# A change to a kernel

A Trainium2 kernel in raw Bass. Each change is traced through the code before it is run; then its result is given, and at the end why.

## The inputs

From the reference program:

~~~python
kernel_name = 'mk_recurrent_d1_jaxref_r8_6f15f0'
~~~

The reference program's inputs, by name, type and shape:

~~~text
L0_attn_x: float32 [2, 1024, 256]
L0_attn_Wq: float32 [2048, 256]
L0_attn_Wk: float32 [512, 256]
L0_attn_Wv: float32 [512, 256]
L0_attn_Wo: float32 [256, 2048]
L0_attn_qn_w: float32 [128]
L0_attn_kn_w: float32 [128]
L0_ffn_in_gamma: float32 [256]
L0_ffn_in_beta: float32 [256]
L0_ffn_agg_w: float32 [256, 256]
L0_ffn_agg_b: float32 [256]
L0_ffn_pn_gamma: float32 [256]
L0_ffn_pn_beta: float32 [256]
L0_ffn_d1_w: float32 [256, 1024]
L0_ffn_d1_b: float32 [1024]
L0_ffn_d2_w: float32 [1024, 256]
L0_ffn_d2_b: float32 [256]
L0_ffn_bc_w: float32 [256, 256]
L0_ffn_bc_b: float32 [256]
L0_ffn_gate_w: float32 [256, 256]
L0_ffn_gate_b: float32 [256]
L0_ffn_out_gamma: float32 [256]
L0_ffn_out_beta: float32 [256]
~~~

## The kernel

This version passes the check below. Parts that the changes do not touch are left out, as marked.

~~~python
import concourse.bass as bass
from concourse import mybir
from contextlib import ExitStack
F32 = mybir.dt.float32
F32R = mybir.dt.float32r
BF16 = mybir.dt.bfloat16
ALU = mybir.AluOpType
ACT = mybir.ActivationFunctionType
AX = mybir.AxisListType
BATCH, T, D = 2, 1024, 256
HEADS, KV, DH = 16, 4, 128
G = HEADS // KV
WINDOW = 64
HID, K_STEPS = 1024, 4
TILES = BATCH * T // 128
STEPS = TILES * KV
DC = D // 128
HC = HID // 128
# ... lines 19 to 27 stand in the diff
            return ctx.enter_context(nc.sbuf_tensor(name, shape, dt))
        def pb(name, shape=(128, 512)):
            return ctx.enter_context(nc.psum_tensor(name, list(shape), F32))
        def sem(name):
            return ctx.enter_context(nc.semaphore(name))
        Wq = sb("Wq", [128, 2, KV, DC, 512], F32R)
        Wk = sb("Wk", [128, 2, DC, 512], F32R)
        Wv = sb("Wv", [128, 2, DC, 512], F32R)
        Wo = sb("Wo", [128, 2, HEADS, D], F32R)
# ... lines 37 to 44 stand in the diff
        prob = [store[:, 512 * k:512 * k + 512] for k in (6, 7)]
        cosq, sinq, cosk, sink = (sb(f"rope{k}", [128, TPB, DH]) for k in range(4))
        bc128 = sb("bc128", [128, 2 * D + 2 * DH])
        out_gamma, out_beta = bc128[:, 0:D], bc128[:, D:2 * D]
        maskt = sb("maskt", [128, 4, 2, 128], BF16)
        identf = sb("identf", [128, 128])
        identb = sb("identb", [128, 128], BF16)
        neghalf, eps_x, eps_n, eps_r = (sb(n, [128, 4]) for n in ("neghalf", "eps_x", "eps_n", "eps_r"))
# ... lines 53 to 72 stand in the diff
        xT = [sb(f"xT{k}", [128, 2, DC, 128], F32R) for k in (0, 1)]
# ... lines 74 to 83 stand in the diff
        junkk = sb("junkk", [128, 512], BF16)
        lst = sb("lst", [128, 6])
        lmv = sb("lmv", [128, 2])
        lve = sb("lve", [128, 1])
        lrs = sb("lrs", [128, 1])
# ... lines 89 to 98 left out
        nb = [sb(f"nb{k}", [128, 4]) for k in (0, 1)]
        rsum = [sb(f"rsum{k}", [128, 4]) for k in (0, 1)]
# ... lines 101 to 115 stand in the diff
        l_vup = [sem("l_vup0"), sem("l_vup1")]
# ... lines 117 to 123 stand in the diff
            sem(n) for n in ("a_xhi", "a_qT", "a_ssq", "a_kss", "a_vhi", "a_kT", "a_pt", "a_exp", "a_ct",
                             "a_gate", "a_silu"))
        d_lst, d_lmv, d_xn, d_xlo, d_rope, d_krope, d_kadd, d_vlo, d_r2, d_mx, d_nb, d_pt, d_ct, d_rinv = (
            sem(n) for n in ("d_lst", "d_lmv", "d_xn", "d_xlo", "d_rope", "d_krope", "d_kadd", "d_vlo", "d_r2", "d_mx",
                             "d_nb", "d_pt", "d_ct", "d_rinv"))
        d_gu, d_gst, d_gmv, d_g1, d_g2, d_gg, d_out = (
            sem(n) for n in ("d_gu", "d_gst", "d_gmv", "d_g1", "d_g2", "d_gg", "d_out"))
# ... lines 131 to 149 stand in the diff
        def tile_exists(n):
            return not isinstance(n, int) or 0 <= n < TILES
        def later(n, least=1):
            return not isinstance(n, int) or n >= least
        def wait(eng, s, n):
            if later(n):
                eng.wait_ge(s, n)
        def program(engine, slot):
# ... lines 158 to 161 left out
                    slot(i, k, 8 * i + k)
            for k in range(8 + 8):
# ... lines 164 to 192 stand in the diff
                if j == 0 and tile_exists(n) and (not own or n + 2 < TILES):
                    sp.wait_ge(d_xn, n + 1)
# ... lines 195 to 197 left out
                if j == 2 and tile_exists(n):
                    sp.wait_ge(d_vlo, n + 1)
                    wait(sp, pe_C, 4 * n - 4)
# ... lines 201 to 210 left out
                if j == 3 and tile_exists(n):
                    if later(n, 2):
                        sp.wait_ge(st_out[par], 16 * i)
# ... lines 214 to 216 left out
            for par in (0, 1):
                sp.wait_ge(l_vup[par], 16 * PAIRS)
# ... lines 219 to 255 stand in the diff
                    last = nc.tensor.transpose(TR[1][:, 128 * c:128 * c + 128], xn[par][:, 128 * c:128 * c + 128],
                                               identf[:, :])
                last.then_inc(pe_xT, 1)
            def product(dst, par, w, start):
                for c in range(DC):
                    for p, q in ((0, 0), (0, 1), (1, 0)):
                        last = nc.tensor.matmul(dst, xT[par][:, p, c, :], w[:, q, c, :],
# ... lines 263 to 270 stand in the diff
                first = isinstance(i, int) and i == 0
                if exists(s, 2):
                    t = s - 2
                    pe.wait_ge(p_add, t + 1)
                    if j == 0:
                        wait(pe, d_pt, t - 1)
                    if j in (1, 2):
                        wait(pe, a_qT, t)
# ... lines 279 to 285 left out
                if j == 2 and tile_exists(n):
                    pe.wait_ge(p_k, n + 1)
                    wait(pe, d_pt, 4 * n - 1)
                    for h in range(KV):
                        last = nc.tensor.transpose(TR[1][:, 128 * h:128 * h + 128], kt1[:, 128 * h:128 * h + 128],
                                                   identf[:, :])
                    last.then_inc(pe_kT, 1)
                if exists(s, 5):
                    t = s - 5
                    jt, pt = (k - 5) % 4, ((k - 5) // 4) % 2
                    pe.wait_ge(d_ct, t + 1)
# ... lines 297 to 303 stand in the diff
                                                    cT[(k - 5) % 2][:, p, h, :, :].rearrange("p u t -> p (u t)"),
                                                    Wo[:, q, G * jt + h, :],
                                                    start=(jt == 0 and h == 0 and p + q == 0),
                                                    stop=(jt == KV - 1 and h == G - 1 and p == 1))
                    last.then_inc(pe_O, 1)
                if exists(s, 2):
                    t = s - 2
                    jt, pt = (k - 2) % 4, ((k - 2) // 4) % 2
# ... lines 312 to 336 left out
                if exists(s, 3):
# ... lines 338 to 345 left out
                    if j in (1, 3):
                        wait(pe, d_pt, t)
                    for c in range(4):
                        last = nc.tensor.transpose(TR[tr[1]][:, 128 * c:128 * c + 128],
                                                   prob[(k - 3) % 2][:, 128 * c:128 * c + 128], identf[:, :])
# ... lines 351 to 357 stand in the diff
                    else:
                        pe.wait_ge(a_ssq, s)
                    product(PA[(par + Q_P[j]) % 2][:, :], par, Wq[:, :, j], True)
# ... lines 361 to 377 stand in the diff
                        nc.tensor.matmul(dst, gb_sel[:, :], gb_part[:, :], start=True, stop=False)
                        product(dst, par, Wg, False)
# ... lines 380 to 382 left out
                if exists(s, 3):
                    t = s - 3
                    jt, pt = (k - 3) % 4, ((k - 3) // 4) % 2
# ... lines 386 to 390 left out
                    for u in range(2):
                        V = (Vb, Va)[u][pt]
                        for p, q in ((0, 0), (0, 1), (1, 0)):
                            last = nc.tensor.matmul(
# ... lines 395 to 397 left out
                    last.then_inc(pe_C, 1)
            program(nc.tensor, slot)
# ... lines 400 to 422 stand in the diff
                    act.wait_ge(pe_xT, n + 1)
                    x_hi(n, par)
                if exists(s, 2):
                    t = s - 2
                    act.wait_ge(pe_T, t + 1)
                    wait(act, pe_S, t - 1)
                    nc.scalar.activation(qT[k % 2], TR[1 if j == 3 else 0][:, :], ACT.Identity).then_inc(a_qT, 1)
                if j == 2 and tile_exists(n):
                    act.wait_ge(pe_kT, n + 1)
# ... lines 432 to 443 stand in the diff
                    wait(act, pe_O, t - 1)
                    nc.scalar.activation(cT[k % 2][:, 0].rearrange("p h u t -> p u h t"),
                                         CT[:, :].rearrange("p (u h t) -> p u h t", u=2, h=G),
                                         ACT.Identity).then_inc(a_ct, 1)
                if exists(s, 1):
                    t = s - 1
                    jt, pt = (k - 1) % 4, ((k - 1) // 4) % 2
# ... lines 451 to 453 left out
                    for h in range(G):
                        last = nc.scalar.activation(junk[:, 128 * h:128 * h + 128],
                                                    PA[(pt + Q_P[jt]) % 2][:, 128 * h:128 * h + 128], ACT.Square,
                                                    accum_out=ss[(k - 1) % 2][:, h:h + 1])
                    last.then_inc(a_ssq, 1)
                if j == 1 and tile_exists(n):
                    act.wait_ge(d_krope, n + 1)
                    wait(act, p_kve, n)
                    wait(act, a_kss, n)
                    for h in range(KV):
                        last = nc.scalar.activation(junkk[:, 128 * h:128 * h + 128],
# ... lines 465 to 470 stand in the diff
                    nc.scalar.activation(gth[:, :], PA[(par + Q_G) % 2][:, 0:D], ACT.Tanh, scale=0.5).then_inc(a_gate, 1)
                if exists(s, 3):
                    t = s - 3
                    act.wait_ge(pe_X, t + 1)
                    wait(act, pe_C, t - 1)
                    nc.scalar.activation(pT[(k - 3) % 2][:, 0],
                                         TR[0 if j >= 2 else 1][:, :].rearrange("p (a u c) -> p a u c", a=2, u=2),
                                         ACT.Identity).then_inc(a_pt, 1)
# ... lines 479 to 494 left out
        def _(pool):
            def rsqrt(dst, tmp, src, eps, s_tmp, n_tmp, s_dst):
                p, w = tmp.shape[0], tmp.shape[-1]
                nc.gpsimd.tensor_tensor(tmp, src, eps[0:p, 0:w], ALU.add).then_inc(s_tmp, 1)
                pool.wait_ge(s_tmp, n_tmp)
                nc.gpsimd.tensor_tensor(dst, tmp, neghalf[0:p, 0:w], ALU.pow).then_inc(s_dst, 1)
            nc.gpsimd.memset(eps_x[:, :], EPS_X)
            nc.gpsimd.memset(eps_n[:, :], EPS_N)
            nc.gpsimd.memset(eps_r[:, :], DH * EPS_R)
            nc.gpsimd.memset(neghalf[:, :], -0.5).then_inc(p_init, 1)
# ... lines 505 to 520 stand in the diff
                    t = s - 3
                    pool.wait_ge(d_rinv, t + 1)
                    p3 = prob[(k - 3) % 2].rearrange("p (c n) -> p c n", c=4)
                    nc.gpsimd.tensor_tensor(p3, p3, rinv[(k - 3) % 2][:, :].unsqueeze(2).to_broadcast([128, 4, 128]),
                                            ALU.mult).then_inc(p_norm, 1)
# ... lines 526 to 557 left out
        def _(dve):
            chain = [0]
            def link(ins):
                chain[0] += 1
                ins.then_inc(f_link, 1)
# ... lines 563 to 570 stand in the diff
                                        xT[par][:, 0, :, :].bitcast(F32), ALU.subtract).then_inc(d_xlo, 1)
            def x_stats(n, par):
                nc.vector.bn_stats(lst[:, :], xt[par][:, :]).then_inc(d_lst, 1)
                dve.wait_ge(l_x[0], 16)
                dve.wait_ge(d_lst, n)
                nc.vector.bn_aggr(lmv[:, :], lst[:, :]).then_inc(d_lmv, 1)
            def x_norm(n, par):
                dve.wait_ge(p_lrs, n + 1)
# ... lines 579 to 667 stand in the diff
                nc.vector.tensor_tensor(dst_c.rearrange("p (h d) -> p h d", h=4),
                                        bank.rearrange("p (h d) -> p h d", h=4), c, ALU.mult)
# ... lines 670 to 672 left out
            def slot(i, k, s):
# ... lines 674 to 697 left out
                if j == 1 and tile_exists(n):
                    dve.wait_ge(pe_pa, JOBS * n + Q_K + 1)
                    wait(dve, pe_kT, n)
                    rotate(kt1[:, :], kt2[:, :], PA[(par + Q_K) % 2][:, :], cosk, sink, (i % 4) * 2 + par)\
                        .then_inc(d_krope, 1)
                if exists(s, 4):
                    t = s - 4
                    dve.wait_ge(a_ct, t + 1)
                    nc.vector.tensor_tensor(cT[k % 2][:, 1].rearrange("p h u t -> p u h t"),
# ... lines 707 to 716 stand in the diff
                    wait(dve, a_exp, t - 1)
                    nc.vector.tensor_reduce(nmx[k % 2][:, :], SC[k % 2][:, :].rearrange("p (c n) -> p c n", c=4), AX.X,
                                            ALU.max, negate=True).then_inc(d_mx, 1)
# ... lines 720 to 725 stand in the diff
                        for u in range(2):
                            last = nc.vector.tensor_copy(r2[k % 2][64 * hh:64 * hh + 64, :, u],
                                                         rq[k % 2][64 * u:64 * u + 64, hh::2])
                    last.then_inc(d_r2, 1)
# ... lines 730 to 774 left out
def kernel(**inputs):
# ... lines 776 to 782 left out
    def col(v):
        return v.reshape(-1, 128).T
    arrays = {
# ... lines 786 to 791 left out
        "aggw": parts(a["f_agg_w"]),
        "d1w": parts(a["f_d1_w"]),
# ... lines 794 to 801 stand in the diff
    inv = np.float32(1.0) / np.float32(10000.0) ** (np.arange(0, DH, 2, dtype=np.float32) / np.float32(DH))
    ang = np.arange(T, dtype=np.float32)[:, None] * inv[None, :].astype(np.float32)
    cos, sin = np.cos(ang), np.sin(ang)
    rope = np.stack([np.concatenate([cos, cos], 1), np.concatenate([-sin, sin], 1)])
# ... lines 806 to 808 left out
    before = (key >= 64) & (key >= tok + 64)
    same = (key < 64) & (key <= tok)
# ... lines 811 to 821 stand in the diff
    out = nc.dram_tensor("out", (BATCH, T, D), F32, kind="ExternalOutput").ap()
    build(nc, out=out, **aps)
    return run(nc, [arrays], core_ids=[0]).results[0]["out"]
~~~

## The check

Each version is built for the chip and then run in the instruction-level simulator with its race detector on. The run must end, and the outputs must be finite and agree with the reference within bounds. A version can fail by a data race, a semaphore race, a deadlock, NaN or inf, wrong values, a read of memory that it has not written, or a refusal by the build. The simulator fills memory that was never written with NaN and refuses most reads of bytes that still belong to an earlier tile.

## Change 1, to the kernel above

~~~diff
--- before.py
+++ after.py
@@ -19,9 +19,8 @@
 TPB = T // 128
 PAIRS = TILES // 2
 EPS_X, EPS_N, EPS_R = 1e-5, 1e-6, 1e-6
-CH = 1024
 Q_P, Q_K, Q_V, Q_G, JOBS = (0, 2, 4, 6), 1, 3, 5, 7
-def build(nc, x, wq, wk, wv, wo, gw, aggw, d1w, d2w, bcw, cols, rows2, rows128, gbrow, rope, masks, sels, out):
+def build(nc, x, wq, wk, wv, wo, gw, aggw, d1w, d2w, bcw, cols, bcrow, rows128, gbrow, rope, masks, ident, out):
     ctx = ExitStack()
     with ctx:
         def sb(name, shape, dt=F32):
@@ -37,8 +36,7 @@
         Wg = sb("Wg", [128, 2, DC, D], F32R)
         gb_part = sb("gb_part", [128, D], F32R)
         gb_sel = sb("gb_sel", [128, 128], F32R)
-        store = sb("store", [128, 4 * CH])
-        stage = [store[:, CH * k:CH * k + CH] for k in range(4)]
+        store = sb("store", [128, 4 * 1024])
         t1 = [store[:, 512 * k:512 * k + 512] for k in (0, 1)]
         t2 = [store[:, 512 * k:512 * k + 512] for k in (2, 3)]
         qT = [store[:, 512 * k:512 * k + 512] for k in (4, 5)]
@@ -53,20 +51,20 @@
         hb = sb("hb", [128, BATCH, D])
         d1_s = sb("d1_s", [128, DC, HID])
         d2_s = sb("d2_s", [128, HC, D])
-        colv = sb("colv", [128, HC + 4 * DC])
-        sel2 = sb("sel2", [2, BATCH, 128])
-        fst = sb("fst", [2, 6])
-        fmv = sb("fmv", [2, 2])
-        fve = sb("fve", [2, 1])
-        frs = sb("frs", [2, 1])
-        tT = sb("tT", [128, DC, 2])
+        colv = sb("colv", [128, HC + 8 * DC])
+        mean_w = sb("mean_w", [128, 128])
+        f_cent, f_sq, f_sc, f_t, th, thb = (sb(n, [128, DC, 2]) for n in ("f_cent", "f_sq", "f_sc", "f_t", "th", "thb"))
+        fve = sb("fve", [128, 2])
+        frs = sb("frs", [128, 2])
         zz = sb("zz", [128, HC, 2])
         hT = sb("hT", [128, HC, 2])
         late = sb("late", [128, 8 * D])
         gth, gu, gz, gsl, gy, so, gg = (late[:, D * k:D * k + D] for k in range(7))
         agg_s = late[:, 0:DC * D].rearrange("p (c d) -> p c d", c=DC)
         bc_s = late[:, DC * D:2 * DC * D].rearrange("p (c d) -> p c d", c=DC)
-        fx, fy, th, thb = (late[0:2, D * k:D * k + D] for k in range(4, 8))
+        thB = late[:, 4 * D:6 * D].rearrange("p (b c t) -> p b c t", b=BATCH, c=DC)
+        gbh = late[0:64, 6 * D:7 * D].bitcast(F32R)
+        bcb = late[:, 7 * D:8 * D]
         xt = [sb(f"xt{k}", [128, D]) for k in (0, 1)]
         xr = [sb(f"xr{k}", [128, D]) for k in (0, 1)]
         xn = [sb(f"xn{k}", [128, D]) for k in (0, 1)]
@@ -74,10 +72,9 @@
         kTb = [sb(f"kT{k}", [128, KV, 192]) for k in (0, 1)]
         Va = [sb(f"Va{k}", [128, 2, 512], F32R) for k in (0, 1)]
         Vb = [sb(f"Vb{k}", [128, 2, 512], F32R) for k in (0, 1)]
-        kt1 = sb("kt1", [128, 512])
-        kt2 = sb("kt2", [128, 512])
-        gbr = kt1[0:64, 0:D]
-        aggb, d2b, bcb = kt2[0:2, 0:D], kt2[0:2, D:2 * D], kt1[0:2, D:2 * D]
+        kt = sb("kt", [128, 2 * 512])
+        kt1, kt2 = kt[:, 0:512], kt[:, 512:1024]
+        gbr = xr[0][0:64, :]
         kss = sb("kss", [128, KV])
         kr = sb("kr", [128, KV])
         kr2 = sb("kr2", [128, KV])
@@ -101,15 +98,18 @@
         rinv = [sb(f"rinv{k}", [128, 4]) for k in (0, 1)]
         pT = [sb(f"pT{k}", [128, 2, 2, 2, 128], F32R) for k in (0, 1)]
         cT = [sb(f"cT{k}", [128, 2, G, 2, 64], F32R) for k in (0, 1)]
-        gbh = cT[0][0:64, 0, 0:2].rearrange("p h u t -> p (h u t)")
         PA = [pb("pa0"), pb("pa1")]
         TR = [pb("tr0"), pb("tr1")]
         SC = [pb("sc0"), pb("sc1")]
         CT = pb("ct")
         OU = pb("ou")
-        l_stage = [sem(f"l_stage{k}") for k in range(4)]
-        l_b128, l_gb, l_sel, l_mask, l_ident, l_ffn, l_small = (
-            sem(n) for n in ("l_b128", "l_gb", "l_sel", "l_mask", "l_ident", "l_ffn", "l_small"))
+        F_MEAN, F_VAR, F_D1, F_TH = OU[:, 0:2], OU[:, 2:4], OU[:, 4:4 + 2 * HC], OU[:, 4 + 2 * HC:4 + 2 * HC + 2 * DC]
+        d1_b = colv[:, 0:HC]
+        in_gamma, in_beta, pn_gamma, pn_beta, agg_b, d2_b = (
+            colv[:, HC + DC * k:HC + DC * k + DC].unsqueeze(2).to_broadcast([128, DC, 2]) for k in range(6))
+        x_last = colv[:, HC + 6 * DC:HC + 8 * DC].rearrange("p (c b) -> p c b", b=2)
+        l_b128, l_gb, l_mask, l_ident, l_cols, l_agg, l_d1, l_d2, l_bc, l_bcb = (
+            sem(n) for n in ("l_b128", "l_gb", "l_mask", "l_ident", "l_cols", "l_agg", "l_d1", "l_d2", "l_bc", "l_bcb"))
         l_x = [sem("l_x0"), sem("l_x1")]
         l_xr = [sem("l_xr0"), sem("l_xr1")]
         l_vlow = [sem("l_vlow0"), sem("l_vlow1")]
@@ -117,7 +117,7 @@
         st_out = [sem("st_out0"), sem("st_out1")]
         a_whi, d_wlo, p_init, d_tab, d_one = (sem(n) for n in ("a_whi", "d_wlo", "p_init", "d_tab", "d_one"))
         f_dve, f_act, f_pe, f_pool = sem("f_dve"), sem("f_act"), sem("f_pe"), sem("f_pool")
-        f_link, f_mv, f_ve, f_thb = sem("f_link"), sem("f_mv"), sem("f_ve"), sem("f_thb")
+        f_link, f_ve, f_gam, f_thb = sem("f_link"), sem("f_ve"), sem("f_gam"), sem("f_thb")
         pe_xT, pe_pa, pe_T, pe_kT, pe_S, pe_X, pe_C, pe_O = (
             sem(n) for n in ("pe_xT", "pe_pa", "pe_T", "pe_kT", "pe_S", "pe_X", "pe_C", "pe_O"))
         a_xhi, a_qT, a_ssq, a_kss, a_vhi, a_kT, a_pt, a_exp, a_ct, a_gate, a_silu = (
@@ -131,19 +131,24 @@
         p_lve, p_lrs, p_add, p_sse, p_r, p_norm, p_kve, p_kr, p_k, p_gy, p_gve, p_grs, p_fin = (
             sem(n) for n in ("p_lve", "p_lrs", "p_add", "p_sse", "p_r", "p_norm", "p_kve", "p_kr",
                              "p_k", "p_gy", "p_gve", "p_grs", "p_fin"))
-        chunks = [(wk, Wk[:, 0], Wk[:, 1]), (wv, Wv[:, 0], Wv[:, 1])]
-        chunks += [(wq[:, g], Wq[:, 0, g], Wq[:, 1, g]) for g in range(KV)]
-        chunks += [(gw, Wg[:, 0], Wg[:, 1])]
-        chunks += [(wo[:, h:h + 4], Wo[:, 0, h:h + 4], Wo[:, 1, h:h + 4]) for h in range(0, HEADS, 4)]
+        quarter = [store[:, 1024 * k:1024 * k + 1024] for k in range(4)] + [kt[:, :]]
+        def wq_parts(g):
+            return wq[:, g], Wq[:, 0, g], Wq[:, 1, g]
+        def wo_parts(g):
+            return wo[:, G * g:G * g + G], Wo[:, 0, G * g:G * g + G], Wo[:, 1, G * g:G * g + G]
+        chunks = [(*wq_parts(0), quarter[0]), (wk, Wk[:, 0], Wk[:, 1], quarter[1]),
+                  (wv, Wv[:, 0], Wv[:, 1], quarter[4]),
+                  (*wq_parts(1), quarter[0]), (*wq_parts(2), quarter[1]), (*wq_parts(3), quarter[2]),
+                  (gw, Wg[:, 0], Wg[:, 1], quarter[3]),
+                  (*wo_parts(0), quarter[4]), (*wo_parts(1), quarter[0]), (*wo_parts(2), quarter[1]),
+                  (*wo_parts(3), quarter[2])]
+        W_Q, W_K, W_V, W_G, W_O = (0, 3, 4, 5), 1, 2, 6, (7, 8, 9, 10)
         NW = len(chunks)
-        NCH = NW + 2
-        def width(src):
-            n = 1
-            for a in src.shape[1:]:
-                n *= a
-            return n
-        def staged(k, like):
-            return stage[k % 4][:, 0:width(like)].rearrange("p (a b) -> p a b", b=like.shape[-1])
+        l_w = [sem(f"l_w{k}") for k in range(NW)]
+        l_cos, l_sin = sem("l_cos"), sem("l_sin")
+        def staged(k):
+            src, hi, _, place = chunks[k]
+            return place[:, 0:hi.shape[1] * hi.shape[2]].rearrange("p (a b) -> p a b", b=hi.shape[2])
         block = ctx.enter_context(nc.Block())
         def exists(s, lag=0):
             return not isinstance(s, int) or 0 <= s - lag < STEPS
@@ -164,29 +169,33 @@
                 slot(PAIRS - 1 + k // 8, k % 8, 8 * (PAIRS - 1) + k)
         @block.sync
         def _(sp):
-            sp.dma_start(fx[:, :], x[:, T - 1, :]).then_inc(l_small, 16)
-            sp.dma_start(colv[:, :], cols).then_inc(l_small, 16)
-            for k, dst in enumerate((aggb, d2b, bcb)):
-                sp.dma_start(dst, rows2[D * k:D * k + D].partition_broadcast(2)).then_inc(l_small, 16)
-            sp.dma_start(sel2[:, :, :], sels[0:2, 0:2 * 128].rearrange("p (a b) -> p a b", a=2)).then_inc(l_small, 16)
+            sp.dma_start(colv[:, :], cols).then_inc(l_cols, 16)
             sp.dma_start(xt[0][:, :], x[0, 0:128, :]).then_inc(l_x[0], 16)
+            sp.dma_start(identf[:, :], ident).then_inc(l_ident, 16)
+            sp.dma_start(agg_s[:, :, :], aggw).then_inc(l_agg, 16)
+            def load_w(k):
+                sp.dma_start(staged(k), chunks[k][0]).then_inc(l_w[k], 16)
+            sp.dma_start(d1_s[:, :, :], d1w).then_inc(l_d1, 16)
+            load_w(0)
+            sp.dma_start(d2_s[:, :, :], d2w).then_inc(l_d2, 16)
+            sp.dma_start(bc128[:, :], rows128.partition_broadcast(128)).then_inc(l_b128, 16)
+            for k, sem_r in ((0, l_cos), (1, l_sin)):
+                sp.dma_start(quarter[2 + k].rearrange("p (m d) -> p m d", d=DH), rope[:, k, :, :]).then_inc(sem_r, 16)
+            load_w(1)
             sp.dma_start(xt[1][:, :], x[0, 128:256, :]).then_inc(l_x[1], 16)
-            sp.dma_start(identf[:, :], sels[:, 256:384]).then_inc(l_ident, 16)
-            for dst, src in ((agg_s, aggw), (d1_s, d1w), (d2_s, d2w), (bc_s, bcw)):
-                sp.dma_start(dst[:, :, :], src).then_inc(l_ffn, 16)
-            sp.dma_start(bc128[:, :], rows128.partition_broadcast(128)).then_inc(l_b128, 16)
             sp.dma_start(gbr[0:1, :], gbrow).then_inc(l_gb, 16)
             sp.dma_start(gbr[32:33, :], gbrow).then_inc(l_gb, 16)
+            load_w(2)
             sp.dma_start(maskt[:, 0:2, :, :], masks).then_inc(l_mask, 16)
-            for k in range(NCH):
-                if k >= 4:
-                    sp.wait_ge(a_whi, min(k - 3, NW))
-                    sp.wait_ge(d_wlo, min(k - 3, NW))
-                if k < NW:
-                    sp.dma_start(staged(k, chunks[k][0]), chunks[k][0]).then_inc(l_stage[k % 4], 16)
+            for k, before in ((3, 0), (4, 1), (5, None), (6, None), (7, 2), (8, 3), (9, 4), (10, 5)):
+                if before is None:
+                    sp.wait_ge(d_tab, 1)
                 else:
-                    sp.dma_start(stage[k % 4].rearrange("p (m d) -> p m d", d=DH),
-                                 rope[:, k - NW, :, :]).then_inc(l_stage[k % 4], 16)
+                    sp.wait_ge(a_whi, before + 1)
+                    sp.wait_ge(d_wlo, before + 1)
+                load_w(k)
+            sp.dma_start(bc_s[:, :, :], bcw).then_inc(l_bc, 16)
+            sp.dma_start(bcb, bcrow.partition_broadcast(128)).then_inc(l_bcb, 16)
             def slot(i, k, s):
                 par, j, n = k // 4, k % 4, 2 * i + k // 4
                 own = isinstance(i, int)
@@ -219,37 +228,37 @@
                 sp.wait_ge(st_out[par], 16 * PAIRS)
         @block.tensor
         def _(pe):
-            def ffn_turn(dst, src, n_dve):
-                pe.wait_ge(f_dve, n_dve)
+            def f_mean(dst, src, ready):
+                pe.wait_ge(f_dve, ready)
                 for c in range(DC):
-                    last = nc.tensor.transpose(dst[:, 2 * c:2 * c + 2], src[:, 128 * c:128 * c + 128], identf[0:2, 0:2])
+                    last = nc.tensor.matmul(dst, mean_w[:, :], src[:, c, :], start=(c == 0), stop=(c == DC - 1))
                 last.then_inc(f_pe, 1)
-            def rows(dst, lhs, w, chunks_n, n_dve):
-                pe.wait_ge(f_dve, n_dve)
-                for c in range(chunks_n):
-                    last = nc.tensor.matmul(dst, lhs[:, c, :], w[:, c, :], start=(c == 0), stop=(c == chunks_n - 1))
+            def f_product(dst, w, src, n_in, n_out):
+                for m in range(n_out):
+                    for c in range(n_in):
+                        last = nc.tensor.matmul(dst[:, 2 * m:2 * m + 2], w[:, c, 128 * m:128 * m + 128], src[:, c, :],
+                                                start=(c == 0), stop=(c == n_in - 1))
                 last.then_inc(f_pe, 1)
-            pe.wait_ge(l_ident, 16)
-            pe.wait_ge(l_small, 16 * 6)
-            pe.wait_ge(l_ffn, 16 * 4)
-            ffn_turn(TR[0], fy, 1)
-            rows(TR[1][0:2, 0:D], tT, agg_s, DC, 2)
-            for k in range(K_STEPS):
-                ffn_turn(TR[0], fy, 3 + 3 * k)
-                pe.wait_ge(f_dve, 4 + 3 * k)
-                for m in range(HC):
+            def step_mean(k):
+                f_mean(F_MEAN, th, 5 + 4 * k)
+            def step_var(k):
+                f_mean(F_VAR, f_sq, 6 + 4 * k)
+            def step_d1(k):
+                pe.wait_ge(l_d1, 16)
+                pe.wait_ge(f_dve, 7 + 4 * k)
+                f_product(F_D1, d1_s, f_t, DC, HC)
+            def step_d2(k):
+                pe.wait_ge(l_d2, 16)
+                pe.wait_ge(f_act, k + 1)
+                f_product(F_TH, d2_s, hT, HC, DC)
+            def broadcast_rows():
+                pe.wait_ge(l_bc, 16)
+                pe.wait_ge(f_dve, 6 + 4 * K_STEPS)
+                for b in range(BATCH):
                     for c in range(DC):
-                        last = nc.tensor.matmul(SC[0][:, 2 * m:2 * m + 2], d1_s[:, c, 128 * m:128 * m + 128],
-                                                tT[:, c, :], start=(c == 0), stop=(c == DC - 1))
+                        last = nc.tensor.matmul(OU[:, D * b:D * b + D], thB[:, b, c, :], bc_s[:, c, :],
+                                                start=(c == 0), stop=(c == DC - 1))
                 last.then_inc(f_pe, 1)
-                pe.wait_ge(f_act, k + 1)
-                rows(TR[1][0:2, 0:D], hT, d2_s, HC, 5 + 3 * k)
-            ffn_turn(TR[0], th, 3 + 3 * K_STEPS)
-            rows(TR[1][0:2, 0:D], tT, bc_s, DC, 4 + 3 * K_STEPS)
-            pe.wait_ge(f_dve, 5 + 3 * K_STEPS)
-            for b in range(BATCH):
-                last = nc.tensor.matmul(SC[0][:, D * b:D * b + D], sel2[:, b, :], fy[:, :], start=True, stop=True)
-            last.then_inc(f_pe, 1)
             def x_turn(n, par):
                 pe.wait_ge(d_xn, n + 1)
                 for c in range(DC):
@@ -263,8 +272,25 @@
                                                 start=(start and c == 0 and p + q == 0),
                                                 stop=(c == DC - 1 and p == 1))
                 last.then_inc(pe_pa, 1)
-            pe.wait_ge(f_act, K_STEPS + 1)
+            pe.wait_ge(p_init, 5)
+            pe.wait_ge(l_cols, 16)
+            for c in range(DC):
+                last = nc.tensor.matmul(F_MEAN, mean_w[:, :], x_last[:, c, :], start=(c == 0), stop=(c == DC - 1))
+            last.then_inc(f_pe, 1)
+            f_mean(F_VAR, f_sq, 1)
+            f_mean(F_MEAN, th, 2)
+            f_mean(F_VAR, f_sq, 3)
+            pe.wait_ge(l_agg, 16)
+            pe.wait_ge(f_dve, 4)
+            f_product(F_TH, agg_s, f_t, DC, DC)
+            pe.wait_ge(l_ident, 16)
             x_turn(0, 0)
+            for k in range(K_STEPS):
+                step_mean(k)
+                step_var(k)
+                step_d1(k)
+                step_d2(k)
+            broadcast_rows()
             def slot(i, k, s):
                 par, j, n = k // 4, k % 4, 2 * i + k // 4
                 tr = {0: (0, 1), 1: (0, 1), 2: (0, 0), 3: (1, 0)}[j]
@@ -297,7 +323,7 @@
                     if jt == 0:
                         wait(pe, d_out, n - 1)
                     if isinstance(t, int) and t < KV:
-                        pe.wait_ge(d_wlo, 2 + KV + 1 + jt + 1)
+                        pe.wait_ge(d_wlo, W_O[jt] + 1)
                     for h in range(G):
                         for p, q in ((0, 0), (0, 1), (1, 0)):
                             last = nc.tensor.matmul(OU[:, 0:D],
@@ -351,7 +377,7 @@
                     last.then_inc(pe_X, 1)
                 if exists(s):
                     if first:
-                        pe.wait_ge(d_wlo, 2 + j + 1)
+                        pe.wait_ge(d_wlo, W_Q[j] + 1)
                     if j == 0:
                         pe.wait_ge(d_xlo, n + 1)
                         wait(pe, a_gate, n)
@@ -361,17 +387,17 @@
                 if tile_exists(n):
                     if j == 0:
                         if first:
-                            pe.wait_ge(d_wlo, 1)
+                            pe.wait_ge(d_wlo, W_K + 1)
                         wait(pe, a_ssq, 4 * n)
                         product(PA[(par + Q_K) % 2][:, :], par, Wk, True)
                     if j == 1:
                         if first:
-                            pe.wait_ge(d_wlo, 2)
+                            pe.wait_ge(d_wlo, W_V + 1)
                         pe.wait_ge(a_kss, n + 1)
                         product(PA[(par + Q_V) % 2][:, :], par, Wv, True)
                     if j == 2:
                         if first:
-                            pe.wait_ge(d_wlo, 2 + KV + 1)
+                            pe.wait_ge(d_wlo, W_G + 1)
                             pe.wait_ge(d_one, 4)
                         pe.wait_ge(d_vlo, n + 1)
                         dst = PA[(par + Q_G) % 2][:, 0:D]
@@ -400,23 +426,21 @@
         @block.scalar
         def _(act):
             def w_hi(k):
-                act.wait_ge(l_stage[k % 4], 16 * (k // 4 + 1))
-                src, hi, _ = chunks[k]
-                nc.scalar.activation(hi, staged(k, hi), ACT.Identity).then_inc(a_whi, 1)
+                act.wait_ge(l_w[k], 16)
+                nc.scalar.activation(chunks[k][1], staged(k), ACT.Identity).then_inc(a_whi, 1)
             def x_hi(n, par):
                 nc.scalar.activation(xT[par][:, 0, :, :], TR[1][:, 0:D].rearrange("p (c t) -> p c t", c=DC),
                                      ACT.Identity).then_inc(a_xhi, 1)
+            def gelu(k):
+                act.wait_ge(f_dve, 8 + 4 * k)
+                nc.scalar.activation(hT[:, :, :], zz[:, :, :], ACT.Gelu).then_inc(f_act, 1)
             done = 0
             for k in range(K_STEPS):
+                gelu(k)
                 for _ in range(3):
                     if done < NW:
                         w_hi(done)
                         done += 1
-                act.wait_ge(f_dve, 5 + 3 * k)
-                nc.scalar.activation(hT[:, :, :], zz[:, :, :], ACT.Gelu).then_inc(f_act, 1)
-            act.wait_ge(f_pe, 2 + 3 * K_STEPS + 3)
-            nc.scalar.activation(hb[:, :, :], SC[0][:, :].rearrange("p (b d) -> p b d", b=BATCH), ACT.Copy,
-                                 scale=0.5).then_inc(f_act, 1)
             def slot(i, k, s):
                 par, j, n = k // 4, k % 4, 2 * i + k // 4
                 if j == 0 and tile_exists(n):
@@ -432,12 +456,6 @@
                     src = TR[1][:, :].rearrange("p (h t) -> p h t", h=KV)
                     nc.scalar.activation(kTb[par][:, :, 0:128], src, ACT.Identity)
                     nc.scalar.activation(kTb[1 - par][:, :, 128:192], src[:, :, 64:128], ACT.Identity).then_inc(a_kT, 1)
-                if j == 2 and tile_exists(n):
-                    act.wait_ge(pe_pa, JOBS * n + Q_V + 1)
-                    wait(act, l_vlow[par], 16 * i)
-                    wait(act, l_vup[par], 16 * i)
-                    wait(act, pe_C, 4 * n - 4)
-                    nc.scalar.activation(Va[par][:, 0, :], PA[(par + Q_V) % 2][:, :], ACT.Identity).then_inc(a_vhi, 1)
                 if exists(s, 4):
                     t = s - 4
                     act.wait_ge(pe_C, t + 1)
@@ -465,6 +483,12 @@
                                                     PA[(par + Q_K) % 2][:, 128 * h:128 * h + 128], ACT.Square,
                                                     accum_out=kss[:, h:h + 1])
                     last.then_inc(a_kss, 1)
+                if j == 2 and tile_exists(n):
+                    act.wait_ge(pe_pa, JOBS * n + Q_V + 1)
+                    wait(act, l_vlow[par], 16 * i)
+                    wait(act, l_vup[par], 16 * i)
+                    wait(act, pe_C, 4 * n - 4)
+                    nc.scalar.activation(Va[par][:, 0, :], PA[(par + Q_V) % 2][:, :], ACT.Identity).then_inc(a_vhi, 1)
                 if j == 3 and tile_exists(n):
                     act.wait_ge(pe_pa, JOBS * n + Q_G + 1)
                     wait(act, d_gu, n)
@@ -505,16 +529,17 @@
             nc.gpsimd.memset(kTb[0][:, :, 128:192], 0.0).then_inc(p_init, 1)
             nc.gpsimd.memset(Vb[0][:, :, :].bitcast(F32), 0.0).then_inc(p_init, 1)
             nc.gpsimd.memset(gb_part[:, :].bitcast(F32), 0.0).then_inc(p_init, 1)
-            nc.gpsimd.memset(gb_sel[:, :].bitcast(F32), 0.0).then_inc(p_init, 1)
+            nc.gpsimd.memset(gb_sel[:, :].bitcast(F32), 0.0)
+            nc.gpsimd.memset(mean_w[:, :], 1.0 / D).then_inc(p_init, 1)
             pool.wait_ge(p_init, 5)
+            pool.wait_ge(d_lmv, 1)
+            rsqrt(lrs[:, :], lve[:, :], lmv[:, 1:2], eps_x, p_lve, 1, p_lrs)
+            for k in range(2 + K_STEPS):
+                pool.wait_ge(f_ve, k + 1)
+                nc.gpsimd.tensor_tensor(frs[:, :], fve[:, :], neghalf[:, 0:2], ALU.pow).then_inc(f_pool, 1)
             pool.wait_ge(l_mask, 16)
             nc.gpsimd.tensor_copy(maskt[:, 2:4, :, :], maskt[:, 1:2, :, :].to_broadcast([128, 2, 2, 128]))\
                 .then_inc(p_init, 1)
-            pool.wait_ge(d_lmv, 1)
-            rsqrt(lrs[:, :], lve[:, :], lmv[:, 1:2], eps_x, p_lve, 1, p_lrs)
-            for k in range(2 + K_STEPS):
-                pool.wait_ge(f_mv, k + 1)
-                rsqrt(frs[:, :], fve[:, :], fmv[:, 1:2], eps_n if k else eps_x, f_ve, k + 1, f_pool)
             def slot(i, k, s):
                 par, j, n = k // 4, k % 4, 2 * i + k // 4
                 if exists(s, 3):
@@ -563,8 +588,8 @@
                 dve.wait_ge(f_link, chain[0])
             def w_lo(k):
                 dve.wait_ge(a_whi, k + 1)
-                src, hi, lo = chunks[k]
-                nc.vector.tensor_tensor(lo, staged(k, lo), hi.bitcast(F32), ALU.subtract).then_inc(d_wlo, 1)
+                _, hi, lo, _ = chunks[k]
+                nc.vector.tensor_tensor(lo, staged(k), hi.bitcast(F32), ALU.subtract).then_inc(d_wlo, 1)
             def x_lo(n, par):
                 dve.wait_ge(a_xhi, n + 1)
                 nc.vector.tensor_tensor(xT[par][:, 1, :, :], TR[1][:, 0:D].rearrange("p (c t) -> p c t", c=DC),
@@ -579,89 +604,116 @@
                 dve.wait_ge(d_lmv, n + 1)
                 nc.vector.tensor_scalar(xn[par][:, :], xt[par][:, :], lmv[:, 0:1], lrs[:, 0:1], ALU.subtract,
                                         ALU.mult).then_inc(d_xn, 1)
+            def over_rows(v):
+                return v.unsqueeze(1).to_broadcast([128, DC, 2])
+            def f_center(src, n_pe):
+                dve.wait_ge(f_pe, n_pe)
+                link(nc.vector.tensor_tensor(f_cent[:, :, :], src, over_rows(F_MEAN), ALU.subtract))
+                nc.vector.tensor_tensor(f_sq[:, :, :], f_cent[:, :, :], f_cent[:, :, :], ALU.mult).then_inc(f_dve, 1)
+            def f_scale(dst, m, n_pe, gamma, beta, eps):
+                dve.wait_ge(f_pe, n_pe)
+                nc.vector.tensor_scalar(fve[:, :], F_VAR, eps, None, ALU.add).then_inc(f_ve, 1)
+                if gamma is None:
+                    dve.wait_ge(f_pool, m + 1)
+                    nc.vector.tensor_tensor(dst[:, :, :], f_cent[:, :, :], over_rows(frs[:, :]), ALU.mult).then_inc(f_dve, 1)
+                    return
+                nc.vector.tensor_tensor(f_sc[:, :, :], f_cent[:, :, :], gamma, ALU.mult).then_inc(f_gam, 1)
+                dve.wait_ge(f_pool, m + 1)
+                dve.wait_ge(f_gam, m)
+                link(nc.vector.tensor_tensor(f_sc[:, :, :], f_sc[:, :, :], over_rows(frs[:, :]), ALU.mult))
+                nc.vector.tensor_tensor(dst[:, :, :], f_sc[:, :, :], beta, ALU.add).then_inc(f_dve, 1)
+            def step_center(k):
+                f_center(th[:, :, :], 6 + 4 * k)
+                nc.vector.tensor_tensor(thb[:, :, :], th[:, :, :], d2_b, ALU.add).then_inc(f_thb, 1)
+            def step_scale(k):
+                f_scale(f_t, 2 + k, 7 + 4 * k, pn_gamma, pn_beta, EPS_N)
+            def step_hidden(k):
+                dve.wait_ge(f_pe, 8 + 4 * k)
+                nc.vector.tensor_tensor(zz[:, :, :], F_D1.rearrange("p (m b) -> p m b", b=2),
+                                        d1_b.unsqueeze(2).to_broadcast([128, HC, 2]), ALU.add).then_inc(f_dve, 1)
+            def step_thought(k):
+                dve.wait_ge(f_thb, k + 1)
+                dve.wait_ge(f_pe, 9 + 4 * k)
+                nc.vector.tensor_tensor(th[:, :, :], F_TH.rearrange("p (m b) -> p m b", b=2), thb[:, :, :],
+                                        ALU.add).then_inc(f_dve, 1)
+            def copy_thought():
+                dve.wait_ge(f_dve, 5 + 4 * K_STEPS)
+                nc.vector.tensor_copy(thB[:, :, :, :], th[:, :, :].rearrange("p c b -> p b c").unsqueeze(3)
+                                      .to_broadcast([128, BATCH, DC, 128])).then_inc(f_dve, 1)
+            def broadcast_half():
+                dve.wait_ge(l_bcb, 16)
+                link(nc.vector.tensor_scalar(bcb, bcb, 0.5, None, ALU.mult))
+                dve.wait_ge(f_pe, 6 + 4 * K_STEPS)
+                link(nc.vector.scalar_tensor_tensor(out=hb[:, :, :], in0=OU[:, :].rearrange("p (b d) -> p b d", b=BATCH),
+                                                    scalar=0.5, in1=bcb.unsqueeze(1).to_broadcast([128, BATCH, D]),
+                                                    op0=ALU.mult, op1=ALU.add))
+            def gate_bias():
+                dve.wait_ge(l_gb, 32)
+                dve.wait_ge(p_init, 5)
+                link(nc.vector.tensor_copy(gbh[32:33, :], gbr[32:33, :]))
+                nc.vector.tensor_copy(gb_part[0:1, :], gbr[0:1, :])
+                nc.vector.tensor_tensor(gb_part[32:33, :], gbr[32:33, :], gbh[32:33, :].bitcast(F32), ALU.subtract)
+                nc.vector.memset(gb_sel[0:1, :].bitcast(F32), 1.0)
+                nc.vector.memset(gb_sel[32:33, :].bitcast(F32), 1.0).then_inc(d_one, 3)
+            w1 = bc128[:, 2 * D:2 * D + 2 * DH]
+            def rope_weights():
+                dve.wait_ge(l_b128, 16)
+                nc.vector.tensor_scalar(w1[:, 0:DH], w1[:, 0:DH], 1.0, None, ALU.add)
+                link(nc.vector.tensor_scalar(w1[:, DH:2 * DH], w1[:, DH:2 * DH], 1.0, DH ** 0.5, ALU.add, ALU.mult))
+            def rope_table(part, q, loaded):
+                dve.wait_ge(loaded, 16)
+                w = w1[:, DH * q:DH * q + DH].rearrange("p (a d) -> p a d", a=2)
+                if part:
+                    w = w[:, ::-1, :]
+                tab = ((cosq, cosk), (sinq, sink))[part][q]
+                raw = quarter[2 + part].rearrange("p (m a d) -> p m a d", a=2, d=DH // 2)
+                return nc.vector.tensor_tensor(tab[:, :, :].rearrange("p m (a d) -> p m a d", a=2), raw,
+                                               w.unsqueeze(1).to_broadcast([128, TPB, 2, DH // 2]), ALU.mult)
+            dve.wait_ge(l_cols, 16)
+            f_center(x_last, 1)
             dve.wait_ge(l_x[0], 16)
             link(nc.vector.bn_stats(lst[:, :], xt[0][:, :]))
             nc.vector.bn_aggr(lmv[:, :], lst[:, :]).then_inc(d_lmv, 1)
+            f_scale(th, 0, 2, None, None, EPS_X)
+            x_norm(0, 0)
+            f_center(th[:, :, :], 3)
+            f_scale(f_t, 1, 4, in_gamma, in_beta, EPS_N)
             dve.wait_ge(l_ident, 16)
             nc.vector.tensor_copy(identb[:, :], identf[:, :]).then_inc(d_one, 1)
-            x_norm(0, 0)
-            norms = [0]
-            def ffn_norm(dst, src):
-                link(nc.vector.bn_stats(fst[:, :], src[:, :]))
-                norms[0] += 1
-                nc.vector.bn_aggr(fmv[:, :], fst[:, :]).then_inc(f_mv, 1)
-                dve.wait_ge(f_mv, norms[0])
-                dve.wait_ge(f_pool, norms[0])
-                return nc.vector.tensor_scalar(dst[:, :], src[:, :], fmv[:, 0:1], frs[:, 0:1], ALU.subtract, ALU.mult)
-            def ffn_cols(gamma, beta, n_pe):
-                dve.wait_ge(f_pe, n_pe)
-                for c in range(DC):
-                    src = TR[0][:, 2 * c:2 * c + 2]
-                    if gamma is None:
-                        last = nc.vector.tensor_copy(tT[:, c, :], src)
-                    else:
-                        last = nc.vector.tensor_scalar(tT[:, c, :], src, colv[:, gamma + c:gamma + c + 1],
-                                                       colv[:, beta + c:beta + c + 1], ALU.mult, ALU.add)
-                last.then_inc(f_dve, 1)
-            done = [0]
-            def some(k):
-                for _ in range(k):
-                    if done[0] < NW:
-                        w_lo(done[0])
-                        done[0] += 1
-            ING, INB, PNG, PNB = (HC + DC * k for k in range(4))
-            dve.wait_ge(l_small, 16 * 6)
-            link(ffn_norm(fx, fx))
-            ffn_norm(fy, fx).then_inc(f_dve, 1)
-            ffn_cols(ING, INB, 1)
-            dve.wait_ge(f_pe, 2)
-            link(nc.vector.tensor_tensor(th[:, :], TR[1][0:2, 0:D], aggb, ALU.add))
+            dve.wait_ge(f_pe, 5)
+            nc.vector.tensor_tensor(th[:, :, :], F_TH.rearrange("p (m b) -> p m b", b=2), agg_b, ALU.add).then_inc(f_dve, 1)
             for k in range(K_STEPS):
-                dve.wait_ge(f_dve, 2 + 3 * k)
-                ffn_norm(fy, th).then_inc(f_dve, 1)
-                nc.vector.tensor_tensor(thb[:, :], th[:, :], d2b, ALU.add).then_inc(f_thb, 1)
-                ffn_cols(PNG, PNB, 3 + 3 * k)
-                some(1)
-                dve.wait_ge(f_pe, 4 + 3 * k)
-                nc.vector.tensor_tensor(zz[:, :, :], SC[0][:, 0:2 * HC].rearrange("p (m b) -> p m b", b=2),
-                                        colv[:, 0:HC].unsqueeze(2).to_broadcast([128, HC, 2]), ALU.add).then_inc(f_dve, 1)
-                some(2)
-                dve.wait_ge(f_thb, k + 1)
-                dve.wait_ge(f_pe, 5 + 3 * k)
-                last = nc.vector.tensor_tensor(th[:, :], TR[1][0:2, 0:D], thb[:, :], ALU.add)
-                if k < K_STEPS - 1:
-                    link(last)
-                else:
-                    last.then_inc(f_dve, 1)
-            ffn_cols(None, None, 3 + 3 * K_STEPS)
-            dve.wait_ge(f_pe, 4 + 3 * K_STEPS)
-            nc.vector.tensor_tensor(fy[:, :], TR[1][0:2, 0:D], bcb, ALU.add).then_inc(f_dve, 1)
-            some(NW)
-            dve.wait_ge(l_gb, 32)
-            dve.wait_ge(p_init, 5)
-            link(nc.vector.tensor_copy(gbh[32:33, :], gbr[32:33, :]))
-            nc.vector.tensor_copy(gb_part[0:1, :], gbr[0:1, :])
-            nc.vector.tensor_tensor(gb_part[32:33, :], gbr[32:33, :], gbh[32:33, :].bitcast(F32), ALU.subtract)
-            nc.vector.memset(gb_sel[0:1, :].bitcast(F32), 1.0)
-            nc.vector.memset(gb_sel[32:33, :].bitcast(F32), 1.0).then_inc(d_one, 3)
-            dve.wait_ge(l_b128, 16)
-            w1 = bc128[:, 2 * D:2 * D + 2 * DH]
-            w1q, w1k = w1[:, 0:DH], w1[:, DH:2 * DH]
-            nc.vector.tensor_scalar(w1q, w1q, 1.0, None, ALU.add)
-            link(nc.vector.tensor_scalar(w1k, w1k, 1.0, DH ** 0.5, ALU.add, ALU.mult))
-            for part, tabs in ((0, (cosq, cosk)), (1, (sinq, sink))):
-                c = NW + part
-                dve.wait_ge(l_stage[c % 4], 16 * (c // 4 + 1))
-                raw = stage[c % 4].rearrange("p (m a d) -> p m a d", a=2, d=DH // 2)
-                for q, tab in enumerate(tabs):
-                    w = w1[:, DH * q:DH * q + DH].rearrange("p (a d) -> p a d", a=2)
-                    if part:
-                        w = w[:, ::-1, :]
-                    last = nc.vector.tensor_tensor(tab[:, :, :].rearrange("p m (a d) -> p m a d", a=2), raw,
-                                                   w.unsqueeze(1).to_broadcast([128, TPB, 2, DH // 2]), ALU.mult)
-            last.then_inc(d_tab, 1)
+                step_center(k)
+                step_scale(k)
+                if k == 0:
+                    gate_bias()
+                    w_lo(0)
+                if k == 1:
+                    w_lo(1)
+                if k == 2:
+                    w_lo(2)
+                    w_lo(3)
+                if k == 3:
+                    w_lo(5)
+                    w_lo(6)
+                step_hidden(k)
+                if k == 0:
+                    rope_weights()
+                    rope_table(0, 0, l_cos)
+                    rope_table(0, 1, l_cos)
+                if k == 1:
+                    rope_table(1, 0, l_sin)
+                    rope_table(1, 1, l_sin).then_inc(d_tab, 1)
+                if k == 2:
+                    w_lo(4)
+                if k == 3:
+                    w_lo(7)
+                step_thought(k)
+            copy_thought()
+            for k in range(8, NW):
+                w_lo(k)
+            broadcast_half()
             dve.wait_ge(d_tab, 1)
-            dve.wait_ge(d_wlo, NW)
             def rotate(dst_c, dst_s, bank, cos, sin, m):
                 c = cos[:, bass.ds(m, 1), :].to_broadcast([128, 4, DH])
                 q = sin[:, bass.ds(m, 1), :].rearrange("p m (a d) -> p m a d", a=2).to_broadcast([128, 4, 2, DH // 2])
@@ -707,10 +759,6 @@
                                             CT[:, :].rearrange("p (u h t) -> p u h t", u=2, h=G),
                                             cT[k % 2][:, 0].rearrange("p h u t -> p u h t").bitcast(F32),
                                             ALU.subtract).then_inc(d_ct, 1)
-                if j == 2 and tile_exists(n):
-                    dve.wait_ge(a_vhi, n + 1)
-                    nc.vector.tensor_tensor(Va[par][:, 1, :], PA[(par + Q_V) % 2][:, :], Va[par][:, 0, :].bitcast(F32),
-                                            ALU.subtract).then_inc(d_vlo, 1)
                 if exists(s, 2):
                     t = s - 2
                     dve.wait_ge(pe_S, t + 1)
@@ -720,6 +768,10 @@
                 if j == 1 and tile_exists(n):
                     dve.wait_ge(d_krope, n + 1)
                     nc.vector.tensor_tensor(kt1[:, :], kt1[:, :], kt2[:, :], ALU.add).then_inc(d_kadd, 1)
+                if j == 2 and tile_exists(n):
+                    dve.wait_ge(a_vhi, n + 1)
+                    nc.vector.tensor_tensor(Va[par][:, 1, :], PA[(par + Q_V) % 2][:, :], Va[par][:, 0, :].bitcast(F32),
+                                            ALU.subtract).then_inc(d_vlo, 1)
                 if exists(s, 2):
                     dve.wait_ge(p_r, t + 1)
                     for hh in range(2):
@@ -794,8 +846,9 @@
         "d2w": parts(a["f_d2_w"], HC),
         "bcw": parts(a["f_bc_w"]),
         "cols": np.ascontiguousarray(np.concatenate(
-            [col(a["f_" + k]) for k in ("d1_b", "in_gamma", "in_beta", "pn_gamma", "pn_beta")], axis=1)),
-        "rows2": np.concatenate([a["f_agg_b"], a["f_d2_b"], a["f_bc_b"]]),
+            [col(a["f_" + k]) for k in ("d1_b", "in_gamma", "in_beta", "pn_gamma", "pn_beta", "agg_b", "d2_b")]
+            + [a["x"][:, T - 1, :].reshape(BATCH, DC, 128).transpose(2, 1, 0).reshape(128, -1)], axis=1)),
+        "bcrow": a["f_bc_b"],
         "rows128": np.concatenate([a["f_out_gamma"], a["f_out_beta"], a["qn_w"], a["kn_w"]]),
         "gbrow": np.ascontiguousarray(a["f_gate_b"].reshape(1, D)),
     }
@@ -811,11 +864,7 @@
     masks = np.stack([np.stack([same, second]), np.stack([same | before, second])])
     arrays["masks"] = np.ascontiguousarray(
         np.where(masks, 0.0, -1e30).transpose(2, 0, 1, 3).astype(ml_dtypes.bfloat16))
-    sels = np.zeros((128, 384), np.float32)
-    sels[0, 0:128] = 1.0
-    sels[1, 128:256] = 1.0
-    sels[:, 256:384] = np.eye(128)
-    arrays["sels"] = sels
+    arrays["ident"] = np.eye(128, dtype=np.float32)
     nc = bacc.Bacc("TRN2", target_bir_lowering=False, num_devices=1)
     aps = {k: nc.dram_tensor(k, v.shape, mybir.dt.from_np(v.dtype), kind="ExternalInput").ap()
            for k, v in arrays.items()}
~~~

### Trace

1. The diff, in order.
- Signature: `rows2`, `sels` become `bcrow`, `ident`; `CH` goes.
- SBUF: `stage` goes; `mean_w`, column-layout `f_cent`, `f_sq`, `f_sc`, `f_t`, `th`, `thb` come; `thB`, `gbh`, `bcb` lie in `late`; `kt` joins `kt1` and `kt2`; `gbr` lies in `xr[0]`.
- PSUM: `F_MEAN`, `F_VAR`, `F_D1`, `F_TH` are columns of `OU`.
- Semaphores: one per load (`l_w[k]`, `l_cols`, `l_agg`, `l_d1`, `l_d2`, `l_bc`, `l_bcb`, `l_cos`, `l_sin`), plus `f_gam`.
- `chunks` is reordered with a place for each; `W_Q`, `W_K`, `W_V`, `W_G`, `W_O` index it.
- SP: new load order and waits on `d_tab`, `a_whi`, `d_wlo`.
- PE: the FFN prologue is rewritten, with `x_turn(0, 0)` inside it.
- ACT: `gelu(k)` now stands ahead of the `w_hi` calls; the `hb` activation goes; `Va` evacuation moves within the slot.
- Pool: `mean_w` memset; `frs` by `pow` only; mask copy later.
- DVE: new prologue, interleaved `w_lo` and tables; `d_vlo` work moves; final `d_wlo` wait goes.
- Host arrays follow.

2. Space and operands. The quarters and `kt` keep old sizes; `mean_w` adds 512 bytes per partition and `thB` sits in `late`, while `sel2` goes, so there is no growth. `F_TH` ends at column 4+16+4 = 24 of a 512-column bank. `f_center(x_last, 1)` has one PSUM input, `F_MEAN`; `step_hidden` has one, `F_D1`. The Trainium skill allows VectorE one tensor input from PSUM, which holds here.

3. First writers for the new reads. `mean_w` is memset with the fifth `p_init` increment, and PE has `pe.wait_ge(p_init, 5)`. `x_last` lies in `colv`, loaded under `l_cols`, which both PE and DVE await at 16. `neghalf` carries the first `p_init` increment and Pool itself waits for 5.

4. Do the FFN counts agree up to the loop? DVE increments of `f_dve`: `f_center(x_last, 1)` gives 1, `f_scale(th, 0, 2, ...)` 2, second `f_center` 3, `f_scale(f_t, 1, 4, ...)` 4, the `agg_b` add 5. PE increments of `f_pe`: first mean 1, variance after `f_dve` 1 gives 2, mean of `th` after 2 gives 3, variance after 3 gives 4, `f_product(F_TH, agg_s, ...)` after 4 gives 5. Each DVE wait of 1, 2, 3, 4, 5 meets its product. PE rewrites `F_MEAN` only once `f_dve` is 2, after DVE has read it, and each `OU` read is separated from the next PE write in this way. Pool takes `d_lmv` 1 and then `f_ve` 1, both issued by DVE ahead of its wait `f_pool` 1. No cycle stands here.

5. Trip k = 0 of the DVE loop. `step_center(0)` waits `f_pe` 6, which `step_mean(0)` gives after `f_dve` 5; `f_dve` becomes 6. `step_scale(0)` waits `f_pe` 7, then `f_pool` 3 and `f_gam` 2. The two gamma calls have m = 1 and m = 2, so `f_gam` reaches 2. `f_dve` becomes 7. PE runs `step_d1(0)` on `f_dve` 7 and gives `f_pe` 8.

6. Does `gate_bias()` clear? It waits `l_gb` 32, two loads of 16 each, and `p_init` 5. It increments `d_one`, never `f_dve`. `gbr` shares `xr[0]`: could a slot load overwrite it early? SP reaches its slots only past `before = 5`, which asks `d_wlo` ≥ 6, and DVE issues every `w_lo` after `gate_bias`. That order closes the alias.

7. The next DVE statement is `w_lo(0)`, still in trip 0 and ahead of `step_hidden(0)`. Its first line is `dve.wait_ge(a_whi, k + 1)`, so it needs `a_whi` ≥ 1. Who increments `a_whi`? Only `w_hi`, on ACT. The ACT prologue is `for k in range(K_STEPS): gelu(k)` followed by up to three `w_hi(done)`. So `w_hi(0)` comes after `gelu(0)`.

8. What does `gelu(0)` await? `act.wait_ge(f_dve, 8 + 4 * k)`, that is 8. Could 8 be reached before `w_lo(0)`? Steps 4 to 6 count 7 increments. The `link` calls go to `f_link`, `thb` to `f_thb`, `fve` to `f_ve`, and the gamma product to `f_gam`. The eighth is the `.then_inc(f_dve, 1)` in `step_hidden(0)`, which DVE issues after `w_lo(0)`. The cycle is: DVE at `a_whi` ≥ 1 needs ACT `w_hi(0)`; ACT at `f_dve` ≥ 8 needs DVE `step_hidden(0)`. Both streams are in order, and no printed line of another engine increments either semaphore.

9. Might a left-out line raise one of them? The ACT prologue from `w_hi` through `gelu` to the loop is printed whole, as is the DVE prologue. Slot code follows the prologues on both engines, so nothing hidden there can run first. DMA arrival does not help either, since `l_w[0]` is awaited only inside `w_hi(0)`, after the blocked wait.

10. The other engines then stop too. PE `step_d2(0)` waits `f_act` 1, given by `gelu(0)`. SP waits `d_tab` 1 for chunk 5, after first asking `a_whi` 1 for chunk 3. Pool waits `f_ve` 4.

11. Remaining places, briefly. The `w_lo` order over the trips is 0; 1; 2, 3, then 4; 5, 6, then 7; and 8 to 10 after. It is ascending, so count waits such as `W_O[jt] + 1` name the right chunk. Chunk 9 into `quarter[1]` awaits 5, the completion of chunk 4. Later ACT batches are 0–2, 3–5, 6–8, 9–10. In trip 1 `w_lo(1)` needs `a_whi` 2 from the first batch; in trip 2 `w_lo(3)` needs 4 from the second. In trip 3 `w_lo(6)` needs 7, from the batch behind `gelu(2)`, already released. Only trip 0 closes a cycle. The slot moves of `Va` and `d_vlo` come far later and cannot be met first.

12. Weighing. The accesses before the stall are ordered by counts that agree, and no operand found above breaks a rule. The cycle between `w_lo(0)` and `gelu(0)` depends on no timing and arises on every schedule in the first thinking step. The forecast is a deadlock, with DVE held on `a_whi` and ACT on `f_dve`.

Verdict before the run: it deadlocks (chance of passing: 3 in 100).

### Result

The version deadlocked.

~~~text
DeadlockException: Deadlock detected!
simulate(): machine quiescent with 67 timeline(s) still parked — deadlock:
  core 0 I-1917: parked on SemWait { wait: SyncWait { sync_type: semaphore, id: 125, ant_name: Some("f_dve"), wait_mode: sem_ge_imm, wait_value: Some(8), wait_reg: None }, receive_overhead_ns: 8 }
  core 0 I-2677: parked on SemWait { wait: SyncWait { sync_type: semaphore, id: 130, ant_name: Some("f_ve"), wait_mode: sem_ge_imm, wait_value: Some(4), wait_reg: None }, receive_overhead_ns: 35 }
[cut]
~~~

## Trying a fix

Steps 7 and 8 found it. The parked `f_dve` wait for 8 is ACT's `gelu(0)`; the `f_ve` wait for 4 is Pool's, held downstream. The rest is cut. Moving `w_lo(0)` behind `step_hidden(0)` releases `gelu(0)` and keeps ACT's new order.

~~~diff
--- before.py
+++ after.py
@@ -688,5 +688,4 @@
                 if k == 0:
                     gate_bias()
-                    w_lo(0)
                 if k == 1:
                     w_lo(1)
@@ -702,4 +701,5 @@
                     rope_table(0, 0, l_cos)
                     rope_table(0, 1, l_cos)
+                    w_lo(0)
                 if k == 1:
                     rope_table(1, 0, l_sin)
~~~

`f_dve` reaches 8 before DVE needs `a_whi` 1, so `gelu(0)` and then `w_hi(0)` can run. Chunk order and all counts stay the same. Later trips need `a_whi` 2, 3, 4, 5, 6, 7 and 8 only from batches already released, and SP's waits point backwards. The risk left is a hidden fault in the slots, some of whose lines are left out. Chance of passing: 87 in 100.

The patched version passed the check.

The pass confirms that the cycle is gone and that the later trips' waits on `a_whi`, behind the unchanged ACT batches, can be met; the patched version was not run on a chip. The patch cures the fault. It gives up the place of `w_lo(0)` ahead of `step_hidden(0)`. `step_thought(0)` and SP's load of chunk 3 stand behind `gelu(0)` and `w_hi(0)` with or without the patch, the load by the new ACT order. No other printed place needs the same mend.

## Why change 1 failed

The code decides this: on two in-order engines, an increment that one awaits must not stand behind a wait that needs the other's later work. The passing kernel ran up to three `w_hi(done)` calls ahead of each gelu wait, so chunk 0's high part did not depend on the FFN loop. The change reversed that order.

A chip would hang as well (not run): the Trainium skill page on debugging hangs names unsatisfiable semaphore waits as a cause.

The trace in hindsight. The forecast was right, and by the true cause; steps 7 and 8 decided it. Step 9 rightly found both prologues printed whole. Step 10 names two SP waits and puts `a_whi` 1 for chunk 3 first. That one is where SP is parked, so it never reaches the `d_tab` wait. The patched version keeps the ACT batches and the ascending `w_lo` order that step 11 counts. Its pass bears out that only trip 0 closed a cycle.

To carry over. When a prologue interleaves side work with a semaphore-linked loop on two in-order engines, write out both streams for the first trip and for each trip whose side work differs, and check that each awaited increment is issued ahead of any wait that depends on it.
